# A change to a kernel

A Trainium2 kernel in raw Bass. Each change is traced through the code before it is run; then its result is given, and at the end why.

## The inputs

From the reference program:

~~~python
kernel_name = 'mk_xattn_ffn_d1_seqx_r4_43d380'
~~~

The reference program's inputs, by name, type and shape:

~~~text
x: float32 [4, 512, 512]
ctx_512: float32 [4, 512, 128]
L0_xattn_W_k: float32 [128, 128]
L0_xattn_b_k: float32 [128]
L0_xattn_ln_gamma: float32 [512]
L0_xattn_ln_beta: float32 [512]
L0_ffn_Wg: float32 [8, 512, 512]
L0_ffn_Wu: float32 [8, 512, 512]
L0_ffn_Wd: float32 [8, 512, 512]
L0_ffn_Ga: float32 [2, 512, 64]
L0_ffn_Gb: float32 [2, 64, 512]
L0_ffn_Ua: float32 [2, 512, 64]
L0_ffn_Ub: float32 [2, 64, 512]
L0_ffn_Da: float32 [2, 512, 64]
L0_ffn_Db: float32 [2, 64, 512]
L0_ffn_Wr: float32 [512, 8]
L0_ffn_temperature: float32 [1]
~~~

## The kernel

This version passes the check below. Parts that the changes do not touch are left out, as marked.

~~~python
import math
from contextlib import ExitStack
import concourse.bass as bass
from concourse import mybir
B, S, D = 4, 512, 512
C = 128
E, F, R = 8, 512, 64
P = 128
KT = D // P
FT = F // P
TT = S // P
NBLK = B
LORA_EXPERTS = 2
POSITIONS = E
# ... lines 15 to 17 left out
EARLIER = FT
UNIT_CREDIT = 2
# ... lines 20 to 29 left out
OUT_BANK = [0, 1]
SIM_BANK = [2, 3, 0, 1]
STEPS = 2 * (POSITIONS - 1)
SWAP = POSITIONS - 1
GATE, UP = 0, 1
BANK_B, BANK_C = 1, 2
COMBO = {1: 2, 2: 3, 3: 7, 4: 1, 5: 4, 6: 5, 7: 6}
C12, C11, C22, C21 = 0, 1, 2, 3
DOWN_ORDER = (0, 2, 1, 3)
LORA_JOBS = ((0, 2), (0, 0), (0, 1), (1, 2), (1, 0), (1, 1))
HALF = S // 2
FIRST, SECOND, WHOLE = slice(0, HALF), slice(HALF, S), slice(0, S)
def xattn_ffn_kernel(nc, x, xT, ctxT, wkT, bk, gamma, beta, wg, wu, wd, loraT, lora, wr, temperature, out):
# ... lines 43 to 47 left out
    with ExitStack() as ctx:
        def sb(name, shape, dt=fp32):
            return ctx.enter_context(nc.sbuf_tensor(name, shape, dt))
        def sem(name):
            return ctx.enter_context(nc.semaphore(name))
# ... lines 53 to 55 left out
        def at(name, kb, shape, dt=fp32):
            return nc.alloc_sbuf_tensor_at(name, shape, dt, offset=arena_at + int(kb * KB))
        xacc = at("xacc", 0, [P, B * TT * D])
        xT_hi = at("xT_hi", 32, [P, B * KT * S], f32r)
        xT_lo = at("xT_lo", 64, [P, B * KT * S], f32r)
# ... lines 61 to 67 left out
        mid = at("mid", 188, [P, 2, S])
        zt = at("zt", 192, [P, TT, S])
        lora_a, lora_b, lora_w = (at(name, kb, shape) for name, kb, shape in
# ... lines 71 to 77 stand in the diff
        t3_sum = at("t3_sum", 64 + 8, [P, 2 * S])
        piece = [at(f"piece{i}", kb, [P, 8, 2 * P]) for i, kb in enumerate((48, 120, 56))]
        piece_lo = [at(f"piece_lo{i}", kb, [P, 8, 2 * P], f32r) for i, kb in enumerate((48, 120, 56))]
# ... lines 81 to 84 left out
        mids = [at(f"mids{h}", kb, [P, FT, S]) for h, kb in enumerate((176, 152))]
        mids_lo = [at(f"mids_lo{h}", kb, [P, FT, S], f32r) for h, kb in enumerate((176, 152))]
        mids_hi = [at(f"mids_hi{h}", kb, [P, FT, S], f32r) for h, kb in enumerate((168, 144))]
        gates = [at(f"gates{m}", kb, [P, 4, S]) for m, kb in enumerate((192, 184))]
        p5_sb = sb("p5_sb", [P, S])
        u2_sb = at("u2_sb", 80, [P, 2, 2048])[:, :, 1792:2048]
# ... lines 91 to 97 stand in the diff
        wr_sb = sb("wr_sb", [P, KT, E])
        temp_sb = sb("temp_sb", [P, 1])
        inv_temp = sb("inv_temp", [P, 1])
# ... lines 101 to 103 left out
        fold = sb("fold", [2 * E, E])
# ... lines 105 to 125 left out
        def in_raw(first, n):
            return w_raw[:, :, :, :].rearrange("p m k c -> p (m k c)")[:, first * 512:(first + n) * 512]
        x_cols = in_raw(0, 4).rearrange("p (k i) -> p k i", k=4)
        kv = in_raw(4, 1).rearrange("p (j d) -> p j d", j=4)
# ... lines 130 to 136 stand in the diff
        ident = in_raw(10, 1)[:, 2 * C:2 * C + P]
        gamma_sb = in_raw(11, 1)
        tiles = ctx.enter_context(nc.psum_tensor("tiles", [P, 4, 512], fp32))
        gate_up = ctx.enter_context(nc.psum_tensor("gate_up", [P, 4, 512], fp32))
# ... lines 141 to 158 left out
        lora_hi = sem("lora_hi")
        lora_a_split_done = sem("lora_a_split_done")
        lora_b_split_done = sem("lora_b_split_done")
# ... lines 162 to 178 left out
        sim_mm = sem("sim_mm")
# ... lines 180 to 184 left out
        x2_ready = sem("x2_ready")
        xT_hi_ready = sem("xT_hi_ready")
        xT_lo_ready = sem("xT_lo_ready")
        logitsT_mm = sem("logitsT_mm")
        logitsT_read = sem("logitsT_read")
        logits_mm = sem("logits_mm")
# ... lines 191 to 197 left out
        hi_made = sem("hi_made")
        lo_made = sem("lo_made")
# ... lines 200 to 212 stand in the diff
        piece_summed = sem("piece_summed")
        piece_hi_made = sem("piece_hi_made")
# ... lines 215 to 218 left out
        p_mm = [None] + [sem(f"p{i}_mm") for i in range(1, 8)]
# ... lines 220 to 225 left out
        mids_hi_made = sem("mids_hi_made")
        mids_lo_made = sem("mids_lo_made")
        d_mm = sem("d_mm")
        d_added = sem("d_added")
        merged_stored = sem("merged_stored")
        def reach(eng, s, count):
            if not isinstance(count, int) or count > 0:
                eng.wait_ge(s, count)
        def tile_of(a, t):
# ... lines 235 to 240 stand in the diff
            return xT[:, a * KT * S:(a + 1) * KT * S].rearrange("p (k i) -> p k i", k=KT)
        def expert_of(k):
            s = 1 + k % SWAP
# ... lines 244 to 247 left out
        def x_operand(i, kt):
            cols = slice(kt * S, (kt + 1) * S)
            if i in (4, 5, 6):
                return tx_hi[:, i - 4, cols], tx_lo[:, i - 4, cols]
            first = {1: 0, 2: 2, 7: KT, 3: KT + 2}[i] + kt
            cols = slice(first * S, (first + 1) * S)
# ... lines 254 to 260 left out
        def _(sp):
# ... lines 262 to 270 left out
            def load_next_piece(j):
                if j < 4 * STEPS:
                    sp.wait_ge(p_mm[4], j - 2)
                    load_piece(j)
            def load_wd(k):
                sp.dma_start(wd_raw[:, :, :], weights_of(k, 2).rearrange("(k p) f -> p k f", p=P)).then_inc(wd_loaded, 16)
            def load_lora(job):
                e, m = LORA_JOBS[job]
                for rows in (slice(0, R), slice(R, 2 * R)):
                    sp.dma_start(lora_a[rows, :], loraT[m, e, :, :]).then_inc(lora_loaded, 16)
                    sp.dma_start(lora_b[rows, :], lora[m, e, :, :]).then_inc(lora_loaded, 16)
                sp.dma_start(lora_w[:, :, :], (wg, wu, wd)[m][e, :, :].rearrange("(k p) f -> p k f", p=P)).then_inc(lora_loaded, 16)
            def store_merged(job):
                e, m = LORA_JOBS[job]
                sp.wait_ge(lora_added, 2 * job + 2)
                sp.dma_start(merged[e, m, :, :].rearrange("(k p) f -> p k f", p=P), lora_w[:, :, :]).then_inc(merged_stored, 16)
# ... lines 287 to 313 left out
            for a in range(2, B):
                sp.wait_ge(kv_mm, 2 * a)
# ... lines 316 to 361 stand in the diff
        @block.gpsimd
        def _(pool):
# ... lines 364 to 366 left out
            nc.gpsimd.memset(fold[:, :], 0.0).then_inc(consts_made, 1)
# ... lines 368 to 370 left out
            nc.gpsimd.affine_select(out=below[:, :, :], in_=below[:, :, :], compare_op=ALU.is_gt, fill=0.0,
                                    base=0, pattern=[[1, E], [-1, E]], channel_multiplier=0).then_inc(masks_made, 1)
            for i in range(2):
                nc.gpsimd.affine_select(out=fold[:, :], in_=fold[:, :], compare_op=ALU.not_equal, fill=1.0,
                                        base=-i * E, pattern=[[-1, E]], channel_multiplier=1).then_inc(masks_made, 1)
# ... lines 376 to 386 left out
            def low_part(n, f, tokens=WHOLE):
                pool.wait_ge(hi_made, n * FT + f + 1 + EARLIER)
                if tokens == WHOLE:
                    pool.wait_ge(down_mm, n * TT + BLOCK_CREDIT)
                nc.gpsimd.tensor_tensor(mid_lo[:, f, tokens], mid[:, f % 2, tokens], plain(mid_hi[:, f, tokens]),
                                        ALU.subtract).then_inc(lo_made, 1)
            def first_gate_up_low_parts(pieces):
                for f in pieces:
                    cols = slice(f * P, (f + 1) * P)
                    pool.wait_ge(w_hi_made, f + 1)
                    for m in range(2):
                        ins = nc.gpsimd.tensor_tensor(w_lo[:, m, :, cols], first_raw(m)[:, :, cols],
                                                      plain(w_hi[:, m, :, cols]), ALU.subtract)
                    ins.then_inc(w_gu_ready, 1)
            def first_down_low_part(k):
                pool.wait_ge(w_hi_made, 5)
# ... lines 403 to 425 stand in the diff
            half_inverse_root(0, 2)
            first_gate_up_low_parts((1, 2, 3))
            for f in range(FT):
# ... lines 429 to 432 left out
            def first_expert(n, tokens=WHOLE):
# ... lines 434 to 436 left out
                low_part(n, 2, tokens)
                inverse_root(n + 1, 2)
                low_part(n, 3, tokens)
# ... lines 440 to 467 stand in the diff
            act.dma_start(bk_col[:, :], bk.rearrange("(d o) -> d o", o=1)).then_inc(bk_loaded, 16)
            act.wait_ge(consts_made, 4)
            nc.scalar.activation(half_less_center[:, :], neg_half[:, 0:1], ACT.Copy, scale=2 * GOLDEN_CENTER - 1)\
              .then_inc(center_made, 1)
            def split_gate_up(g, f, src):
                cols = slice(f * P, (f + 1) * P)
                for m in range(2):
                    ins = nc.scalar.activation(w_hi[:, m, :, cols], src(m)[:, :, cols], ACT.Copy)
                ins.then_inc(w_hi_made, 1)
            def split_down(src):
                nc.scalar.activation(w_hi[:, 2, :, :], src(2), ACT.Copy).then_inc(w_hi_made, 1)
            def raw(m):
                return w_raw[:, m, :, :]
            def unit(n, f, tokens=WHOLE):
# ... lines 482 to 527 left out
            def lora_high_parts(q):
                act.wait_ge(lora_loaded, 80 * q + 80)
                nc.scalar.activation(lora_a_split[:, :], lora_a[:, :], ACT.Copy).then_inc(lora_hi, 1)
                nc.scalar.activation(lora_b_hi[:, :], lora_b[:, :], ACT.Copy).then_inc(lora_hi, 1)
# ... lines 532 to 577 left out
            first_expert(B - 2, False)
            unit(B - 1, 0)
# ... lines 580 to 586 stand in the diff
                if j < 4 * STEPS:
                    act.wait_ge(piece_summed, 4 * j + 4)
                    nc.scalar.activation(piece_hi[j % 3][:, :, :], piece[j % 3][:, 1:8, :], ACT.Copy)\
                       .then_inc(piece_hi_made, 1)
            def wd_high_part(k):
                act.wait_ge(wd_loaded, 16 * k + 16)
                nc.scalar.activation(wd_hi[:, :, :], wd_raw[:, :, :], ACT.Copy).then_inc(wd_hi_made, 1)
            def copy_p1(j):
                act.wait_ge(p_mm[1], j + 1)
                reach(act, c_made[C11], j)
                nc.scalar.activation(s1_sb[:, :], gate_bank(j), ACT.Copy).then_inc(s1_made, 1)
            def copy_p5(j):
                act.wait_ge(p_mm[5], j + 1)
                reach(act, c_made[C22], j)
                nc.scalar.activation(p5_sb[:, :], gate_up[:, BANK_B, :], ACT.Copy).then_inc(p5_made, 1)
            def copy_u2(j):
                act.wait_ge(p_mm[6], j + 1)
                reach(act, c_made[C12], j)
                nc.scalar.activation(u2_sb, rows_of(gate_bank(j)), ACT.Copy).then_inc(u2_made, 1)
            def gate_silu(k, m, c):
                j = 4 * k + m
                if c == C21:
                    act.wait_ge(p_mm[4], j + 1)
                    nc.scalar.activation(gates[m][:, c, :], gate_bank(j), ACT.Silu).then_inc(gates_made, 1)
                else:
                    act.wait_ge(c_made[c], j + 1)
                    nc.scalar.activation(gates[m][:, c, :], gates[m][:, c, :], ACT.Silu).then_inc(gates_made, 1)
            def mid_high_part(k, m, c):
# ... lines 615 to 701 stand in the diff
        def _(dve):
            dve.sem_inc(mid_made, UNIT_CREDIT)
# ... lines 704 to 780 left out
            def add_attention(a, ts=range(TT)):
                for t in ts:
# ... lines 783 to 785 left out
                    nc.vector.scalar_tensor_tensor(tile_of(a, t), zt[:, t, :], rsum[:, t:t + 1], tile_of(a, t),
                                                   ALU.mult, ALU.add).then_inc(x2_ready, 1)
            def ln2_stats(a):
                dve.wait_ge(x2_ready, a * TT + TT)
                set_eps(2, 0, LN_EPS)
                for t in range(TT):
                    nc.vector.bn_stats(bn[:, t, :], tile_of(a, t)).then_inc(bn_done[2], 1)
# ... lines 793 to 799 stand in the diff
                nc.vector.tensor_scalar(z[:, :, :], banks[:, 3, 0:TT * E].rearrange("p (t e) -> p t e", t=TT),
                                        1.0, None, ALU.mult).then_inc(logits_read, 1)
            def router(a):
                count = [0]
                def step(ins):
                    ins.then_inc(router_dve, 1)
                    count[0] += 1
                    dve.wait_ge(router_dve, a * ROUTER_STEPS + count[0])
# ... lines 808 to 837 left out
            def unit(n, f, tokens=WHOLE):
                u = n * FT + f + EARLIER
                dve.wait_ge(silu_made, u + 1)
                dve.wait_ge(lo_made, u - 1 + UNIT_CREDIT)
                nc.vector.tensor_tensor(mid[:, f % 2, tokens], silu[:, f % 2, tokens], gate_up[:, 2 * (f % 2) + 1, tokens],
                                        ALU.mult).then_inc(mid_made, 1)
# ... lines 844 to 862 left out
            def lora_a_low_part(job):
                dve.wait_ge(lora_hi, 2 * job + 2)
                nc.vector.tensor_tensor(lora_a_split[R:2 * R, :], lora_a[R:2 * R, :], plain(lora_a_split[R:2 * R, :]),
                                        ALU.subtract).then_inc(lora_a_split_done, 1)
            def add_lora(job):
                dve.wait_ge(lora_mm, job + 1)
                for h in range(2):
                    part = lora_w[:, 2 * h:2 * h + 2, :]
                    nc.vector.tensor_tensor(part, part, tiles[:, 2 * h:2 * h + 2, :], ALU.add).then_inc(lora_added, 1)
# ... lines 872 to 883 left out
            def piece_low_part(j):
                if j >= 4 * STEPS:
                    return
                dve.wait_ge(piece_hi_made, j + 1)
                for first, last in ((1, 5), (5, 8)):
                    ins = nc.vector.tensor_tensor(piece_lo[j % 3][:, first:last, :], piece[j % 3][:, first:last, :],
                                                  plain(piece_hi[j % 3][:, first - 1:last - 1, :]), ALU.subtract)
                ins.then_inc(piece_ready, 1)
            def wd_low_part(k):
                dve.wait_ge(wd_hi_made, k + 1)
                for h in range(2):
                    part = slice(2 * h, 2 * h + 2)
                    ins = nc.vector.tensor_tensor(wd_lo[:, part, :], wd_raw[:, part, :], plain(wd_hi[:, part, :]),
                                                  ALU.subtract)
                ins.then_inc(wd_ready, 1)
# ... lines 899 to 919 left out
            def make_mid(k, m, c):
# ... lines 921 to 923 left out
                if c == C21:
                    dve.wait_ge(p_mm[4], j + 1)
                    nc.vector.tensor_tensor(target, gates[m][:, c, :], gate_bank(j), ALU.mult).then_inc(mids_made, 1)
                else:
                    dve.wait_ge(c_made[c], j + 1)
                    nc.vector.tensor_tensor(target, gates[m][:, c, :], target, ALU.mult).then_inc(mids_made, 1)
            def add_down(k, h):
                b, s = 2 * (k // SWAP) + h, 1 + k % SWAP
                for t in range(TT):
                    dve.wait_ge(d_mm, 8 * k + 4 * h + t + 1)
                    nc.vector.scalar_tensor_tensor(tile_of(b, t), tiles[:, t, :],
                                                   rw[:, (b * TT + t) * E + s:(b * TT + t) * E + s + 1], tile_of(b, t),
# ... lines 936 to 949 stand in the diff
              .then_inc(ctx_centered_made, 1)
            dve.wait_ge(kv_mm, 1)
            nc.vector.tensor_scalar(kv, gate_up[:, 2, :].rearrange("p (j d) -> p j d", j=4), 1.0 / S, None, ALU.mult)\
# ... lines 953 to 955 left out
            nc.vector.reciprocal(inv_temp[:, :], temp_sb[:, :]).then_inc(inv_temp_made, 1)
# ... lines 957 to 1021 left out
                accumulate(n, n, 0)
# ... lines 1023 to 1141 stand in the diff
            def three_passes(dst, w_h, w_l, x_h, x_l, first, last):
                nc.tensor.matmul(dst, w_h, x_h, start=first, stop=False)
                nc.tensor.matmul(dst, w_h, x_l, start=False, stop=False)
                return nc.tensor.matmul(dst, w_l, x_h, start=False, stop=last)
            def project_kv(a):
                pe.wait_ge(ctx_centered_made, a + 1)
                for j in range(4):
                    ins = nc.tensor.matmul(gate_up[:, 2, j * C:(j + 1) * C], ctx_centered[:, j * P:(j + 1) * P], wkT_sb,
                                           start=True, stop=True)
                ins.then_inc(kv_mm, 1)
            def project_kvT(a):
                nc.tensor.matmul(gate_up[:, 3, :], wkT_sb, ctxT_sb, start=True, stop=True).then_inc(kv_mm, 1)
            def transpose_tile(dst, src):
                for k in range(KT):
                    ins = nc.tensor.transpose(dst[:, k * P:(k + 1) * P], src[:, k * P:(k + 1) * P], ident[:, :])
# ... lines 1157 to 1164 left out
            def scores(a, t):
                pe.wait_ge(kvT_ready, a + 1)
                pe.wait_ge(outT_ready, 2 * a + (1 if t < 2 else 2))
                nc.tensor.matmul(tiles[:, SIM_BANK[t], :], outT[:, t * P:(t + 1) * P], kvT, start=True, stop=True)\
                  .then_inc(sim_mm, 1)
# ... lines 1170 to 1172 left out
            def route(a, banks):
                for k in range(KT):
                    nc.tensor.matmul(banks[0:2 * E, 2, :], wr_split[:, k, :], block_of(xT_hi, a)[:, k, :],
                                     start=(k == 0), stop=False)
                    ins = nc.tensor.matmul(banks[0:2 * E, 2, :], wr_split[:, k, :], block_of(xT_lo, a)[:, k, :],
                                           start=False, stop=(k == KT - 1))
                ins.then_inc(logitsT_mm, 1)
# ... lines 1180 to 1186 stand in the diff
                pe.wait_ge(mid_made, n * FT + f - 1 + EARLIER + UNIT_CREDIT)
                p = f % 2
                cols = slice(f * P, (f + 1) * P)
# ... lines 1190 to 1227 left out
            def product(j, i, dst, first=False, last=False):
                hi, lo = piece_hi[j % 3], piece_lo[j % 3]
                for kt in range(2):
# ... lines 1231 to 1235 left out
                    ins = nc.tensor.matmul(dst, w_h, x_l, start=False, stop=last and kt == 1, skip_group_check=True)
                ins.then_inc(p_mm[i], 1)
            def fourth(j):
                pe.wait_ge(c_made[C22], j + 1)
                product(j, 4, gate_bank(j), last=True)
            def quad(j, pending):
# ... lines 1242 to 1245 left out
                if j >= 2:
                    before = j - 2
                    if before % 4 < 2:
                        pe.wait_ge(gates_made, 8 * (before // 4) + 4 * (before % 4) + 4)
# ... lines 1250 to 1262 stand in the diff
                pe.wait_ge(s1_made, j + 1)
# ... lines 1264 to 1289 stand in the diff
                if r == 0:
                    pe.wait_ge(acc_done, B * TT + BLOCK_CREDIT)
                if h == 0 and k < len(LORA_JOBS):
                    pe.wait_ge(lora_added, 2 * k + 2)
                for i, f in enumerate(DOWN_ORDER):
                    pe.wait_ge(mids_lo_made, 8 * k + 2 * i + 2 - h)
                    for t in range(TT):
# ... lines 1297 to 1299 left out
                        ins = three_passes(tiles[:, t, :], mids_hi[h][:, f, toks], mids_lo[h][:, f, toks],
# ... lines 1301 to 1431 left out
~~~

## The check

Each version is built for the chip and then run in the instruction-level simulator with its race detector on. The run must end, and the outputs must be finite and agree with the reference within bounds. A version can fail by a data race, a semaphore race, a deadlock, NaN or inf, wrong values, a read of memory that it has not written, or a refusal by the build. The simulator fills memory that was never written with NaN and refuses most reads of bytes that still belong to an earlier tile. The race detector takes semaphore waits and drains, with what follows from them, as order. Queue order serves between TensorE's matmuls and transposes, except in the row-tile case below; on another engine it does not order a compute instruction's write after an earlier compute instruction's read, whatever the distance. It also counts as data races, when nothing orders them, two engines on one PSUM bank and 32-partition quadrant, reads included; two matmuls from different row tiles of one tiling mode into one bank and quadrant; and two Pool instructions in which different Q7 cores both read or both write the same 16 partitions, the cores being counted from each operand's start partition. A wait on an engine's compute instruction covers its earlier compute instructions. Most reads of SBUF or PSUM bytes last written under another tensor's name are refused, padding included.

## Change 1, to the kernel above

~~~diff
--- before.py
+++ after.py
@@ -71,7 +71,9 @@
                                   (("lora_a", 16, [P, S]), ("lora_b", 20, [P, S]), ("lora_w", 24, [P, 4, S])))
         lora_a_split, lora_b_hi, lora_b_lo = (at(name, kb, [P, S], f32r) for name, kb in
                                               (("lora_a_split", 18), ("lora_b_hi", 22), ("lora_b_lo", 20)))
-        x_sums = at("x_sums", 16, [P, 4, 2 * S])
+        x_back = at("x_back", 16, [P, 4, 2 * S])
+        xT_hi_again = at("xT_hi_again", 32, [P, B * KT * S])
+        xT_lo_again = at("xT_lo_again", 64, [P, B * KT * S])
         tx_hi = at("tx_hi", 96, [P, 3, 2 * S], f32r)
         tx_lo = at("tx_lo", 108, [P, 3, 2 * S], f32r)
         tx_sum = at("tx_sum", 108, [P, 3, 2 * S])
@@ -91,7 +93,8 @@
         beta_at = nc.sbuf_base + (-nc.sbuf_base) % 32
         beta_sb = sb("beta_sb", [P, S])
         s1_sb = nc.alloc_sbuf_tensor_at("s1_sb", [P, S], fp32, offset=beta_at)
-        x_spill = nc.dram_tensor("x_spill", [2, P, KT * S], fp32, kind="Internal").ap()
+        x_spill = nc.dram_tensor("x_spill", [2, 2, P, KT * S], fp32, kind="Internal").ap()
+        x21_spill = nc.dram_tensor("x21_spill", [P, 2 * S], fp32, kind="Internal").ap()
         acc_spill = nc.dram_tensor("acc_spill", [P, 2 * TT * D], fp32, kind="Internal").ap()
         merged = nc.dram_tensor("merged", [LORA_EXPERTS, 3, 512, 512], fp32, kind="Internal").ap()
         bk_col = sb("bk_col", [P, 1])
@@ -130,7 +133,8 @@
         kvT = in_raw(5, 1)
         ctxT_sb = in_raw(6, 1)
         outT = in_raw(7, 1)
-        logitsT = in_raw(8, 1)[0:2 * E, :]
+        logitsT_early = in_raw(8, 1)[0:2 * E, :]
+        logitsT_last = in_raw(4, 1)[0:2 * E, :]
         ctx_centered = in_raw(9, 1)
         xn = [x_cols[:, t, :] for t in range(TT)]
         wkT_sb = in_raw(10, 1)[:, C:2 * C]
@@ -200,13 +204,14 @@
         down_mm = sem("down_mm")
         acc_done = sem("acc_done")
         stored = sem("stored")
-        x_staged = sem("x_staged")
         x_stored = sem("x_stored")
+        x21_stored = sem("x21_stored")
+        x_back_loaded = sem("x_back_loaded")
+        x_again = sem("x_again")
         sums_made = sem("sums_made")
         t_made = sem("t_made")
         t_hi_made = sem("t_hi_made")
         x_ready = sem("x_ready")
-        x_sums_loaded = sem("x_sums_loaded")
         acc_stored = sem("acc_stored")
         acc_loaded = sem("acc_loaded")
         piece_loaded = [sem(f"piece_loaded{i}") for i in range(3)]
@@ -235,6 +240,8 @@
             return xacc[:, bass.ds((a * TT + t) * D, D)]
         def plain(ap):
             return ap.bitcast(fp32)
+        def logitsT_of(a):
+            return logitsT_last if a == B - 1 else logitsT_early
         def first_raw(m):
             return first_raw_all[:, (1 + m) * KT * S:(2 + m) * KT * S].rearrange("p (k i) -> p k i", k=KT)
         def block_of(xT, a):
@@ -316,46 +323,80 @@
                 load_context(a)
                 sp.wait_ge(transposed, (a - 1) * TT)
                 load_xT(a)
-            sp.wait_ge(x_staged, TT)
-            sp.dma_start(x_spill[0, :, :], zt[:, :, :].rearrange("p t c -> p (t c)")).then_inc(x_stored, 16)
+            def store_x(a):
+                sp.wait_ge(xT_lo_ready, (a + 1) * TT)
+                for part, xT_part in enumerate((xT_hi, xT_lo)):
+                    sp.dma_start(x_spill[a - 2, part, :, :], plain(xT_part[:, a * KT * S:(a + 1) * KT * S])).then_inc(x_stored, 16)
+            def quadrant(b, part, first):
+                return x_spill[b, part, :, first * S:(first + 2) * S]
+            def load_back(slot, source):
+                sp.dma_start(x_back[:, slot, :], source).then_inc(x_back_loaded, 16)
+            def load_again(b, first, product):
+                sp.wait_ge(p_mm[product], 4 * SWAP)
+                cols = slice((b * KT + first) * S, (b * KT + first + 2) * S)
+                for part, xT_part in enumerate((xT_hi_again, xT_lo_again)):
+                    sp.dma_start(xT_part[:, cols], quadrant(b, part, first)).then_inc(x_again, 16)
+            store_x(B - 2)
             sp.wait_ge(gu_mm, EARLIER + (B - 1) * FT)
+            sp.wait_ge(x_stored, 32)
             load_piece(0)
-            sp.wait_ge(x_staged, 2 * TT)
-            sp.dma_start(x_spill[1, :, :], zt[:, :, :].rearrange("p t c -> p (t c)")).then_inc(x_stored, 16)
+            store_x(B - 1)
             sp.wait_ge(gu_mm, EARLIER + B * FT)
             load_piece(1)
+            sp.wait_ge(x_stored, 64)
             load_piece(2)
             sp.wait_ge(acc_done, BLOCK_CREDIT + B * TT)
             load_wd(0)
             sp.dma_start(acc_spill, xacc[:, 2 * TT * D:]).then_inc(acc_stored, 16)
+            load_next_piece(3)
             sp.wait_ge(acc_stored, 16)
-            for k in range(STEPS):
+            load_lora(0)
+            load_next_piece(4)
+            load_next_piece(5)
+            store_merged(0)
+            for k in range(1, STEPS):
                 if k < len(LORA_JOBS):
-                    reach(sp, merged_stored, 16 * k)
+                    sp.wait_ge(merged_stored, 16 * k)
                     load_lora(k)
                 if k == SWAP - 1:
                     sp.wait_ge(merged_stored, 16 * len(LORA_JOBS))
-                    sp.wait_ge(x_stored, 32)
-                    for h in range(2):
-                        sp.dma_start(x_sums[:, 2 * h:2 * h + 2, :].rearrange("p g c -> p (g c)"), x_spill[h, :, :])\
-                          .then_inc(x_sums_loaded, 16)
-                if k > 0:
-                    load_next_piece(4 * k + 2)
+                    load_back(0, quadrant(1, 0, 0))
+                    load_back(1, quadrant(1, 1, 0))
+                    load_back(2, quadrant(0, 0, 2))
+                    load_back(3, quadrant(0, 1, 2))
+                load_next_piece(4 * k + 2)
                 if k == SWAP:
                     sp.wait_ge(d_mm, 8 * k)
                     load_wd(k)
                     for i in range(2 * TT):
                         store_out(i, 8 * (k - 1) + i + 1)
-                    sp.wait_ge(x_ready, 11)
+                    sp.wait_ge(x_ready, 8)
                     sp.dma_start(xacc[:, 2 * TT * D:], acc_spill).then_inc(acc_loaded, 16)
                 load_next_piece(4 * k + 3)
+                if k == SWAP - 1:
+                    sp.wait_ge(sums_made, 6)
+                    load_back(1, quadrant(0, 0, 0))
+                    load_back(3, quadrant(0, 1, 0))
+                    sp.dma_start(x21_spill, x_back[:, 2, :]).then_inc(x21_stored, 16)
                 load_next_piece(4 * k + 4)
-                if k not in (0, SWAP):
+                if k == SWAP - 1:
+                    sp.wait_ge(sums_made, 7)
+                    sp.wait_ge(x21_stored, 16)
+                    load_back(3, quadrant(1, 0, 2))
+                    load_back(2, quadrant(1, 1, 2))
+                if k != SWAP:
                     sp.wait_ge(d_mm, 8 * k)
                     load_wd(k)
+                if k == SWAP - 1:
+                    sp.wait_ge(sums_made, 8)
+                    load_back(2, x21_spill)
                 load_next_piece(4 * k + 5)
                 if k < len(LORA_JOBS):
                     store_merged(k)
+                if k == SWAP - 1:
+                    load_again(0, 0, 1)
+                    load_again(1, 2, 3)
+                    load_again(0, 2, 2)
             for i in range(2 * TT):
                 store_out(2 * TT + i, 8 * (STEPS - 1) + i + 1)
             sp.wait_ge(stored, 16 * B * TT)
@@ -403,23 +444,6 @@
                 ins = nc.gpsimd.tensor_tensor(w_lo[:, 2, k, :], first_raw(2)[:, k, :], plain(w_hi[:, 2, k, :]), ALU.subtract)
                 if k == FT - 1:
                     ins.then_inc(w_d_ready, 1)
-            def lora_b_low_part(job):
-                pool.wait_ge(lora_hi, 2 * job + 2)
-                nc.gpsimd.tensor_tensor(lora_b_lo[:, :], lora_b[:, :], plain(lora_b_hi[:, :]), ALU.subtract)\
-                  .then_inc(lora_b_split_done, 1)
-            def stage(a):
-                for k in range(KT):
-                    nc.gpsimd.tensor_tensor(zt[:, k, :], plain(block_of(xT_hi, a)[:, k, :]), plain(block_of(xT_lo, a)[:, k, :]),
-                                            ALU.add).then_inc(x_staged, 1)
-            def x_sum(to, a, first):
-                cols = slice((a * KT + first) * S, (a * KT + first + 2) * S)
-                nc.gpsimd.tensor_tensor(tx_sum[:, to, :], plain(xT_hi[:, cols]), plain(xT_lo[:, cols]), ALU.add)\
-                  .then_inc(sums_made, 1)
-            def mid_low_part(k, m, c):
-                pool.wait_ge(mids_hi_made, 8 * k + 4 * m + c + 1)
-                h, f = 1 if c in (C12, C22) else 0, m if c in (C12, C11) else m + 2
-                nc.gpsimd.tensor_tensor(mids_lo[h][:, f, :], mids[h][:, f, :], plain(mids_hi[h][:, f, :]), ALU.subtract)\
-                  .then_inc(mids_lo_made, 1)
             half_inverse_root(0, 1)
             half_inverse_root(1, 1)
             first_gate_up_low_parts((0,))
@@ -440,28 +464,8 @@
             first_expert(0, SECOND)
             for n in range(1, B - 1):
                 first_expert(n)
-            pool.wait_ge(x2_ready, B * TT)
-            stage(B - 2)
-            pool.wait_ge(xT_lo_ready, B * TT)
-            pool.wait_ge(x_stored, 16)
-            stage(B - 1)
-            low_part(B - 1, 0)
-            low_part(B - 1, 1)
-            pool.wait_ge(transposed, B * TT)
-            pool.wait_ge(logits_mm, B)
-            x_sum(0, 1, 0)
-            x_sum(1, 0, 0)
-            low_part(B - 1, 2)
-            x_sum(2, 1, 2)
-            low_part(B - 1, 3)
-            pool.wait_ge(t_made, 2)
-            x_sum(0, 0, 2)
-            for k in range(STEPS):
-                if k < len(LORA_JOBS):
-                    lora_b_low_part(k)
-                for m in range(2):
-                    for c in (C12, C11, C22, C21):
-                        mid_low_part(k, m, c)
+            for f in range(FT):
+                low_part(B - 1, f)
         @block.scalar
         def _(act):
             act.dma_start(wkT_sb, wkT).then_inc(wk_loaded, 16)
@@ -580,7 +584,7 @@
             unit(B - 1, 1)
             router_functions(B - 1)
             unit(B - 1, 2)
-            def t_high_part(to, source, i, made):
+            def t_high_part(to, source, made):
                 act.wait_ge(t_made, made)
                 nc.scalar.activation(to, source, ACT.Copy).then_inc(t_hi_made, 1)
             def piece_high_part(j):
@@ -615,87 +619,86 @@
                 act.wait_ge(mids_made, 8 * k + 4 * m + c + 1)
                 h, f = 1 if c in (C12, C22) else 0, m if c in (C12, C11) else m + 2
                 nc.scalar.activation(mids_hi[h][:, f, :], mids[h][:, f, :], ACT.Copy).then_inc(mids_hi_made, 1)
+            t_high_part(tx_hi[:, 1, :], tx_sum[:, 1, :], 1)
             unit(B - 1, 3)
+            t_high_part(xT_hi[:, KT * S:KT * S + 2 * S], t3_sum[:, :], 2)
+            act.wait_ge(logits_mm, B)
+            t_high_part(tx_hi[:, 2, :], tx_sum[:, 2, :], 3)
+            t_high_part(tx_hi[:, 0, :], tx_sum[:, 0, :], 4)
             piece_high_part(0)
-            t_high_part(tx_hi[:, 1, :], tx_sum[:, 1, :], 5, 1)
-            t_high_part(xT_hi[:, KT * S:KT * S + 2 * S], t3_sum[:, :], 7, 2)
-            t_high_part(tx_hi[:, 2, :], tx_sum[:, 2, :], 6, 3)
-            t_high_part(tx_hi[:, 0, :], tx_sum[:, 0, :], 4, 4)
-            act.wait_ge(x_staged, 2 * TT)
+            piece_high_part(1)
+            act.wait_ge(x_stored, 64)
             for k in range(STEPS):
                 j = 4 * k
+                lora = k < len(LORA_JOBS)
                 if k == SWAP:
-                    act.wait_ge(x_sums_loaded, 32)
                     mid_high_part(k - 1, 1, C12)
                     mid_high_part(k - 1, 1, C11)
+                    act.wait_ge(p_mm[5], j)
+                    t_high_part(tx_hi[:, 1, :], x_back[:, 1, :], 5)
                     mid_high_part(k - 1, 1, C22)
-                    act.wait_ge(p_mm[1], j)
-                    nc.scalar.activation(xT_hi[:, 0:2 * S], x_sums[:, 0, :], ACT.Copy).then_inc(t_hi_made, 1)
+                    act.wait_ge(p_mm[6], j)
+                    t_high_part(tx_hi[:, 2, :], x_back[:, 3, :], 7)
+                    mid_high_part(k - 1, 1, C21)
+                    act.wait_ge(p_mm[7], j)
+                    t_high_part(xT_hi[:, KT * S:KT * S + 2 * S], x_back[:, 0, :], 6)
+                    act.wait_ge(p_mm[4], j)
+                    t_high_part(tx_hi[:, 0, :], x_back[:, 2, :], 8)
                     piece_high_part(j + 1)
-                    t_high_part(tx_hi[:, 1, :], tx_sum[:, 1, :], 5, 5)
-                    t_high_part(tx_hi[:, 2, :], tx_sum[:, 2, :], 6, 6)
-                    act.wait_ge(p_mm[3], j)
-                    nc.scalar.activation(xT_hi[:, (KT + 2) * S:2 * KT * S], x_sums[:, 3, :], ACT.Copy).then_inc(t_hi_made, 1)
-                    act.wait_ge(p_mm[2], j)
-                    nc.scalar.activation(xT_hi[:, 2 * S:KT * S], x_sums[:, 1, :], ACT.Copy).then_inc(t_hi_made, 1)
-                    t_high_part(xT_hi[:, KT * S:KT * S + 2 * S], t3_sum[:, :], 7, 7)
-                    mid_high_part(k - 1, 1, C21)
-                    t_high_part(tx_hi[:, 0, :], tx_sum[:, 0, :], 4, 8)
+                if k in (0, SWAP):
+                    copy_p1(j)
+                    copy_p5(j)
+                    copy_u2(j)
+                    for c in (C12, C11, C22):
+                        gate_silu(k, 0, c)
+                    copy_p1(j + 1)
                     piece_high_part(j + 2)
-                elif k == 0:
-                    piece_high_part(1)
-                else:
-                    mid_high_part(k - 1, 1, C12)
-                copy_p1(j)
-                if k not in (0, SWAP):
-                    mid_high_part(k - 1, 1, C11)
-                    mid_high_part(k - 1, 1, C22)
-                copy_p5(j)
-                if k not in (0, SWAP):
-                    piece_high_part(j + 1)
-                    mid_high_part(k - 1, 1, C21)
-                copy_u2(j)
-                for c in (C12, C11, C22):
-                    gate_silu(k, 0, c)
-                if k != SWAP:
-                    piece_high_part(j + 2)
-                if k in (0, SWAP):
-                    copy_p1(j + 1)
                     copy_p5(j + 1)
                     gate_silu(k, 0, C21)
                     copy_u2(j + 1)
+                    wd_high_part(k)
                     for c in (C12, C11, C22):
                         gate_silu(k, 1, c)
-                    piece_high_part(j + 3)
-                    if k < len(LORA_JOBS):
-                        lora_high_parts(k)
                     copy_p1(j + 2)
                     copy_p5(j + 2)
                     gate_silu(k, 1, C21)
                     copy_u2(j + 2)
+                    piece_high_part(j + 3)
+                    if lora:
+                        lora_high_parts(k)
                 else:
-                    gate_silu(k, 0, C21)
+                    mid_high_part(k - 1, 1, C12)
+                    copy_p1(j)
+                    mid_high_part(k - 1, 1, C11)
+                    copy_p5(j)
+                    mid_high_part(k - 1, 1, C22)
+                    copy_u2(j)
+                    mid_high_part(k - 1, 1, C21)
+                    piece_high_part(j + 1)
+                    for c in (C12, C11, C22, C21):
+                        gate_silu(k, 0, c)
+                    piece_high_part(j + 2)
                     copy_p1(j + 1)
                     copy_p5(j + 1)
+                    copy_u2(j + 1)
                     piece_high_part(j + 3)
-                    copy_u2(j + 1)
                     for c in (C12, C11, C22, C21):
                         gate_silu(k, 1, c)
-                    if k < len(LORA_JOBS):
+                    if lora:
                         lora_high_parts(k)
                     copy_p1(j + 2)
                     copy_p5(j + 2)
+                    copy_u2(j + 2)
                     piece_high_part(j + 4)
-                    copy_u2(j + 2)
-                wd_high_part(k)
+                    wd_high_part(k)
                 for c in (C12, C11, C22):
                     mid_high_part(k, 0, c)
                 copy_p1(j + 3)
                 copy_p5(j + 3)
+                copy_u2(j + 3)
+                mid_high_part(k, 0, C21)
                 if k in (0, SWAP):
                     piece_high_part(j + 4)
-                mid_high_part(k, 0, C21)
-                copy_u2(j + 3)
             for c in (C12, C11, C22, C21):
                 mid_high_part(STEPS - 1, 1, c)
         @block.vector
@@ -793,7 +796,7 @@
                 spread(2, mv3, a, 1.0, LN_EPS)
             def read_logitsT(a, banks):
                 dve.wait_ge(logitsT_mm, a + 1)
-                nc.vector.tensor_scalar(logitsT, banks[0:2 * E, 2, :], inv_temp[0:2 * E, 0:1], None, ALU.mult)\
+                nc.vector.tensor_scalar(logitsT_of(a), banks[0:2 * E, 2, :], inv_temp[0:2 * E, 0:1], None, ALU.mult)\
                   .then_inc(logitsT_read, 1)
             def read_logits(a, banks):
                 dve.wait_ge(logits_mm, a + 1)
@@ -936,14 +939,25 @@
                                                    ALU.mult, ALU.add).then_inc(d_added, 1)
             def difference(to, left, right):
                 nc.vector.tensor_tensor(to, left, right, ALU.subtract).then_inc(t_made, 1)
-            def x_low_half(count, to, source, hi):
-                dve.wait_ge(t_hi_made, count)
+            def t_low_part(made, to, source, hi):
+                dve.wait_ge(t_hi_made, made)
                 nc.vector.tensor_tensor(to, source, plain(hi), ALU.subtract).then_inc(x_ready, 1)
-            def t_low_part(count, i):
-                if i == 7:
-                    x_low_half(count, xT_lo[:, KT * S:KT * S + 2 * S], t3_sum[:, :], xT_hi[:, KT * S:KT * S + 2 * S])
-                else:
-                    x_low_half(count, tx_lo[:, i - 4, :], tx_sum[:, i - 4, :], tx_hi[:, i - 4, :])
+            t3 = slice(KT * S, KT * S + 2 * S)
+            def x_sum(to, a, first):
+                cols = slice((a * KT + first) * S, (a * KT + first + 2) * S)
+                nc.vector.tensor_tensor(tx_sum[:, to, :], plain(xT_hi[:, cols]), plain(xT_lo[:, cols]), ALU.add)\
+                  .then_inc(sums_made, 1)
+            def back_sum(to, other, loaded):
+                dve.wait_ge(x_back_loaded, 16 * loaded)
+                nc.vector.tensor_tensor(x_back[:, to, :], x_back[:, to, :], x_back[:, other, :], ALU.add).then_inc(sums_made, 1)
+            def mid_low_part(k, m, c):
+                dve.wait_ge(mids_hi_made, 8 * k + 4 * m + c + 1)
+                h, f = 1 if c in (C12, C22) else 0, m if c in (C12, C11) else m + 2
+                nc.vector.tensor_tensor(mids_lo[h][:, f, :], mids[h][:, f, :], plain(mids_hi[h][:, f, :]), ALU.subtract)\
+                  .then_inc(mids_lo_made, 1)
+            def lora_b_low_part(job):
+                nc.vector.tensor_tensor(lora_b_lo[:, :], lora_b[:, :], plain(lora_b_hi[:, :]), ALU.subtract)\
+                  .then_inc(lora_b_split_done, 1)
             context_sum(0)
             dve.wait_ge(ctx_sum_made, 1)
             nc.vector.tensor_scalar(ctx_centered, ctxT_sb, float(S), neg_ctx_sum[:, 0:1], ALU.mult, ALU.add)\
@@ -1023,119 +1037,153 @@
             first_expert(0, True, SECOND)
             first_expert(1, True)
             first_expert(B - 2, False)
+            dve.wait_ge(sim_mm, B * TT)
+            x_sum(0, 1, 0)
+            x_sum(1, 0, 0)
+            dve.wait_ge(sums_made, 2)
+            difference(tx_sum[:, 1, :], tx_sum[:, 0, :], tx_sum[:, 1, :])
             unit(B - 1, 0)
             read_logitsT(B - 1, tiles)
+            dve.wait_ge(transposed, B * TT)
+            x_sum(2, 1, 2)
+            dve.wait_ge(sums_made, 3)
+            difference(t3_sum[:, :], tx_sum[:, 2, :], tx_sum[:, 0, :])
             unit(B - 1, 1)
+            dve.wait_ge(t_made, 2)
+            difference(tx_sum[:, 2, :], tx_sum[:, 2, :], tx_sum[:, 1, :])
             read_logits(B - 1, tiles)
+            x_sum(0, 0, 2)
             router(B - 1)
             unit(B - 1, 2)
-            piece_sums(0)
-            dve.wait_ge(sums_made, 2)
-            difference(tx_sum[:, 1, :], tx_sum[:, 0, :], tx_sum[:, 1, :])
-            unit(B - 1, 3)
-            piece_low_part(0)
-            dve.wait_ge(sums_made, 3)
-            difference(t3_sum[:, :], tx_sum[:, 2, :], tx_sum[:, 0, :])
-            dve.wait_ge(t_made, 1)
-            difference(tx_sum[:, 2, :], tx_sum[:, 2, :], tx_sum[:, 1, :])
-            t_low_part(1, 5)
             dve.wait_ge(sums_made, 4)
             dve.wait_ge(t_made, 3)
             difference(tx_sum[:, 0, :], tx_sum[:, 0, :], tx_sum[:, 2, :])
-            t_low_part(3, 6)
-            t_low_part(2, 7)
-            t_low_part(4, 4)
+            piece_sums(0)
+            t_low_part(1, tx_lo[:, 1, :], tx_sum[:, 1, :], tx_hi[:, 1, :])
+            unit(B - 1, 3)
+            t_low_part(3, tx_lo[:, 2, :], tx_sum[:, 2, :], tx_hi[:, 2, :])
+            t_low_part(2, xT_lo[:, t3], t3_sum[:, :], xT_hi[:, t3])
+            t_low_part(4, tx_lo[:, 0, :], tx_sum[:, 0, :], tx_hi[:, 0, :])
+            piece_low_part(0)
             piece_sums(1)
+            piece_low_part(1)
             dve.wait_ge(rw_ready, B)
             accumulate(B - 1, B - 1, 0)
-            piece_low_part(1)
             for k in range(STEPS):
                 j = 4 * k
+                lora = k < len(LORA_JOBS)
                 if k > 0:
                     combine(k - 1, UP, 1, C22)
                     make_mid(k - 1, 1, C11)
+                    mid_low_part(k - 1, 1, C12)
                     make_mid(k - 1, 1, C22)
+                    mid_low_part(k - 1, 1, C11)
+                if k == SWAP:
+                    dve.wait_ge(x_back_loaded, 16 * 9)
+                    dve.wait_ge(t_made, 7)
+                    difference(x_back[:, 2, :], x_back[:, 2, :], x_back[:, 3, :])
+                    mid_low_part(k - 1, 1, C22)
+                    make_mid(k - 1, 1, C21)
+                    t_low_part(5, tx_lo[:, 1, :], x_back[:, 1, :], tx_hi[:, 1, :])
+                    t_low_part(6, tx_lo[:, 2, :], x_back[:, 3, :], tx_hi[:, 2, :])
+                    mid_low_part(k - 1, 1, C21)
+                    t_low_part(7, xT_lo[:, t3], x_back[:, 0, :], xT_hi[:, t3])
                     piece_sums(j + 1)
-                if k == SWAP:
-                    dve.wait_ge(x_sums_loaded, 32)
-                    dve.wait_ge(p_mm[5], j)
-                    difference(tx_sum[:, 1, :], x_sums[:, 2, :], x_sums[:, 0, :])
-                    dve.wait_ge(p_mm[6], j)
-                    dve.wait_ge(t_made, 5)
-                    difference(tx_sum[:, 2, :], x_sums[:, 3, :], tx_sum[:, 1, :])
-                    dve.wait_ge(p_mm[7], j)
-                    difference(t3_sum[:, :], x_sums[:, 3, :], x_sums[:, 2, :])
+                    t_low_part(8, tx_lo[:, 0, :], x_back[:, 2, :], tx_hi[:, 0, :])
+                    piece_low_part(j + 1)
+                    add_down(k - 1, 0)
+                    add_down(k - 1, 1)
+                elif k > 0:
+                    mid_low_part(k - 1, 1, C22)
                     make_mid(k - 1, 1, C21)
-                    dve.wait_ge(t_made, 6)
-                    difference(tx_sum[:, 0, :], x_sums[:, 1, :], tx_sum[:, 2, :])
-                    piece_low_part(j + 1)
-                    x_low_half(5, xT_lo[:, 0:2 * S], x_sums[:, 0, :], xT_hi[:, 0:2 * S])
-                    t_low_part(6, 5)
-                    t_low_part(7, 6)
-                    x_low_half(8, xT_lo[:, (KT + 2) * S:2 * KT * S], x_sums[:, 3, :], xT_hi[:, (KT + 2) * S:2 * KT * S])
-                    x_low_half(9, xT_lo[:, 2 * S:KT * S], x_sums[:, 1, :], xT_hi[:, 2 * S:KT * S])
-                    t_low_part(10, 7)
-                    t_low_part(11, 4)
-                    add_down(k - 1, 0)
+                    piece_sums(j + 1)
+                if k in (0, SWAP):
+                    for c in (C12, C11, C22):
+                        combine(k, GATE, 0, c)
                     piece_sums(j + 2)
                     piece_low_part(j + 2)
-                    add_down(k - 1, 1)
-                elif k > 0:
-                    make_mid(k - 1, 1, C21)
+                    combine(k, GATE, 1, C12)
+                    combine(k, GATE, 1, C11)
+                    wd_low_part(k)
+                    combine(k, GATE, 1, C22)
+                    piece_sums(j + 3)
+                    if lora:
+                        lora_a_low_part(k)
+                        lora_b_low_part(k)
+                    combine(k, UP, 0, C12)
+                    piece_low_part(j + 3)
+                else:
+                    combine(k, GATE, 0, C12)
+                    mid_low_part(k - 1, 1, C21)
+                    combine(k, GATE, 0, C11)
+                    combine(k, GATE, 0, C22)
                     piece_low_part(j + 1)
-                if k == 0:
-                    dve.wait_ge(lo_made, UNIT_CREDIT + EARLIER + B * FT)
-                for c in (C12, C11, C22):
-                    combine(k, GATE, 0, c)
-                if k != SWAP:
                     piece_sums(j + 2)
                     piece_low_part(j + 2)
-                if k not in (0, SWAP):
+                    if k == SWAP - 1:
+                        back_sum(0, 1, 4)
+                        back_sum(2, 3, 4)
                     if k == SWAP + 1:
                         dve.wait_ge(acc_loaded, 16)
                     add_down(k - 1, 0)
                     piece_sums(j + 3)
+                    combine(k, GATE, 1, C12)
+                    combine(k, GATE, 1, C11)
                     piece_low_part(j + 3)
-                for c in (C12, C11, C22):
-                    combine(k, GATE, 1, c)
-                if k in (0, SWAP):
-                    piece_sums(j + 3)
-                    piece_low_part(j + 3)
-                    if k < len(LORA_JOBS):
+                    combine(k, GATE, 1, C22)
+                    if k == SWAP - 1:
+                        back_sum(1, 3, 6)
+                        dve.wait_ge(sums_made, 7)
+                        difference(x_back[:, 1, :], x_back[:, 0, :], x_back[:, 1, :])
+                        back_sum(3, 2, 8)
+                        dve.wait_ge(sums_made, 8)
+                        difference(x_back[:, 0, :], x_back[:, 3, :], x_back[:, 0, :])
+                        dve.wait_ge(t_made, 6)
+                        difference(x_back[:, 3, :], x_back[:, 3, :], x_back[:, 1, :])
+                    add_down(k - 1, 1)
+                    if lora:
                         lora_a_low_part(k)
-                else:
-                    add_down(k - 1, 1)
+                        lora_b_low_part(k)
                     piece_sums(j + 4)
-                    if k < len(LORA_JOBS):
-                        lora_a_low_part(k)
-                    piece_low_part(j + 4)
+                    combine(k, UP, 0, C12)
                 if k == 0:
                     dve.wait_ge(down_mm, BLOCK_CREDIT + B * TT)
-                else:
-                    dve.wait_ge(d_mm, 8 * k)
-                combine(k, UP, 0, C12)
                 combine(k, UP, 0, C11)
                 make_mid(k, 0, C12)
                 combine(k, UP, 0, C22)
                 make_mid(k, 0, C11)
+                mid_low_part(k, 0, C12)
                 make_mid(k, 0, C22)
-                if k < len(LORA_JOBS):
-                    add_lora(k)
-                wd_low_part(k)
+                mid_low_part(k, 0, C11)
                 if k in (0, SWAP):
+                    if lora:
+                        add_lora(k)
+                    mid_low_part(k, 0, C22)
                     piece_sums(j + 4)
-                make_mid(k, 0, C21)
-                if k in (0, SWAP):
+                    make_mid(k, 0, C21)
                     piece_low_part(j + 4)
+                else:
+                    piece_low_part(j + 4)
+                    mid_low_part(k, 0, C22)
+                    wd_low_part(k)
+                    if lora:
+                        add_lora(k)
+                    make_mid(k, 0, C21)
                 combine(k, UP, 1, C12)
+                mid_low_part(k, 0, C21)
                 combine(k, UP, 1, C11)
                 make_mid(k, 1, C12)
-            combine(STEPS - 1, UP, 1, C22)
-            make_mid(STEPS - 1, 1, C11)
-            make_mid(STEPS - 1, 1, C22)
-            make_mid(STEPS - 1, 1, C21)
-            add_down(STEPS - 1, 0)
-            add_down(STEPS - 1, 1)
+            k = STEPS - 1
+            combine(k, UP, 1, C22)
+            make_mid(k, 1, C11)
+            mid_low_part(k, 1, C12)
+            make_mid(k, 1, C22)
+            mid_low_part(k, 1, C11)
+            mid_low_part(k, 1, C22)
+            make_mid(k, 1, C21)
+            mid_low_part(k, 1, C21)
+            add_down(k, 0)
+            add_down(k, 1)
         @block.tensor
         def _(pe):
             pe.sem_inc(down_mm, BLOCK_CREDIT)
@@ -1180,7 +1228,7 @@
             def logits(a, banks):
                 pe.wait_ge(logitsT_read, a + 1)
                 for t in range(TT):
-                    ins = nc.tensor.matmul(banks[:, 3, t * E:(t + 1) * E], logitsT[:, t * P:(t + 1) * P], fold[:, :],
+                    ins = nc.tensor.matmul(banks[:, 3, t * E:(t + 1) * E], logitsT_of(a)[:, t * P:(t + 1) * P], fold[:, :],
                                            start=True, stop=True)
                 ins.then_inc(logits_mm, 1)
             def unit(n, b, f, tokens=WHOLE, tiles_made=None):
@@ -1250,13 +1298,13 @@
                     else:
                         pe.wait_ge(mids_made, 8 * (before // 4) + 4 * (before % 4 - 2) + 4)
                 if swap:
-                    pe.wait_ge(x_ready, 5)
+                    pe.wait_ge(x_again, 32)
                 product(j, 1, gate_bank(j), first=True)
                 reach(pe, c_made[C12], j)
                 if start:
                     pe.wait_ge(x_ready, 1)
                 if swap:
-                    pe.wait_ge(x_ready, 6)
+                    pe.wait_ge(x_ready, 5)
                 product(j, 5, gate_up[:, BANK_B, :], first=True)
                 if pending:
                     fourth(j - 1)
@@ -1264,26 +1312,26 @@
                 if start:
                     pe.wait_ge(x_ready, 2)
                 if swap:
-                    pe.wait_ge(x_ready, 7)
+                    pe.wait_ge(x_ready, 6)
                 product(j, 6, gate_bank(j))
                 pe.wait_ge(p5_made, j + 1)
                 if swap:
-                    pe.wait_ge(x_ready, 8)
+                    pe.wait_ge(x_again, 64)
                 product(j, 3, gate_up[:, BANK_B, :], last=True)
                 reach(pe, c_made[C11], j)
                 if swap:
-                    pe.wait_ge(x_ready, 9)
+                    pe.wait_ge(x_again, 96)
                 product(j, 2, gate_up[:, BANK_C, :], first=True, last=True)
                 pe.wait_ge(u2_made, j + 1)
                 if start:
                     pe.wait_ge(x_ready, 3)
                 if swap:
-                    pe.wait_ge(x_ready, 10)
+                    pe.wait_ge(x_ready, 7)
                 product(j, 7, gate_bank(j))
                 if start:
                     pe.wait_ge(x_ready, 4)
                 if swap:
-                    pe.wait_ge(x_ready, 11)
+                    pe.wait_ge(x_ready, 8)
             def down_half(k, h, pending):
                 pe.wait_ge(wd_ready, k + 1)
                 r = 2 * k + h
~~~

### Trace

1. The diff, hunk by hunk.
- Arena: `x_sums` becomes `x_back` (16 KB offset, four slots of 2*S fp32). `xT_hi_again` (offset 32) and `xT_lo_again` (offset 64) are new fp32 names.
- DRAM: `x_spill` becomes [2, 2, P, KT*S], and `x21_spill` is new.
- `logitsT` splits into early (`in_raw(8)`) and last (`in_raw(4)`, the bytes of `kv`).
- Semaphores: `x_staged` and `x_sums_loaded` go; `x21_stored`, `x_back_loaded`, `x_again` arrive.
- SP: hi and lo of blocks 2 and 3 are spilled, then reloaded through `load_back` and `load_again`.
- Pool: staging, sums, `mid_low_part` and `lora_b_low_part` leave.
- ACT: new order, with sources in `x_back`.
- DVE: takes over the Pool work, and `back_sum` is new.
- PE: swap waits become `x_again` 32/64/96 and `x_ready` 5..8.

2. Spill before overwrite. `store_x(2)` waits `xT_lo_ready` 12 and gives `x_stored` 32, and `load_piece(0)` waits 32. Piece 0 covers KB 48..56, which is block 2 of `xT_hi` (32+16). Piece 2 covers 56..64, block 3, and waits `x_stored` 64. Piece 1 sits at 120, outside both. The two piece loads are therefore ordered after the spills. The `piece_hi` offsets stand in lines left out, so `piece_high_part(1)`, which precedes ACT's wait on 64, cannot be judged.

3. `lora_*` bytes against `x_back`. KB 16..32 hold lora until job 5. At k=6 the SP waits `merged_stored` 96, which is 6*16, before `load_back(0, ...)`. All six stores have landed by then, and every slot is DMA-written under the name `x_back` before DVE reads it.

4. `x_back_loaded` counts. Four loads give 64, and `back_sum(0, 1, 4)` waits 64. Early sums are four, so the two `back_sum` calls bring `sums_made` to 6. SP waits 6 and loads slots 1 and 3 (96, matched by the argument 6). It then waits `sums_made` 7 and `x21_stored` 16 and loads slots 3 and 2 (128, argument 8). It waits 8 and loads slot 2 (144 = 16*9). Each later load is issued only after DVE consumed the earlier total, so no different increment can meet these waits.

5. Slot arithmetic at k=6. Slot 0 is block 1's first half, slot 2 is block 0's second half, slot 1 block 0's first half, slot 3 block 1's second half. The `difference` calls make t_made 5 (slot 1 = 0-1), 6 (slot 0 = 3-0) and 7 (slot 3 = 3-1). Is slot 0 written at 6 while the difference at 5 still reads it? `dve.wait_ge(sums_made, 8)` waits on a later DVE instruction, which covers the earlier one. The write of slot 3 follows the wait on `t_made` 6. The last one, slot 2 = 2-3, waits 144 and `t_made` 7. These agree with the first-half formulas and ACT's made counts 5, 7, 6, 8.

6. Could the new DVE waits at k=6 deadlock? `back_sum(1, 3, 6)` needs loads SP issues after `load_next_piece(27)` and `sums_made` 6. Pieces 26 and 27 are already loading. `back_sum(3, 2, 8)` sits behind `load_next_piece(28)`, which waits `p_mm[4]` 26, that is `fourth(25)`. That needs `c_made[C22]` 26, made by `combine(k, GATE, 1, C22)`, earlier in DVE order. No circular dependence appears in the printed lines.

7. Early sums on DVE. `x_sum(0, 0, 2)` overwrites `tx_sum` 0, read by the difference that made `t_made` 2. `dve.wait_ge(t_made, 2)` stands before it. The write of `tx_sum` 2 follows the same wait. `t_low_part` writes `tx_lo` 1, `tx_lo` 2 and `tx_lo` 0 in place of `tx_sum` after ACT's counts 1, 3, 4. Each of those bytes is then last written as `tx_lo`, the name PE reads.

8. `logitsT_last` shares `kv`'s region through the same `w_raw` tensor, so no name changes. DVE passes `sim_mm` 16 first, but the last reader of `kv` stands in lines left out.

9. `load_again` destination. `load_again(0, 0, 1)` waits `p_mm[1]` 28, so products 1 of quads 0..27 are finished. It writes `xT_part[:, cols]` with `xT_part` being `xT_hi_again` or `xT_lo_again`. Columns are (0*4+0)*512 to 1024. The others are (1*4+2)*512 = 3072..4096 and (0*4+2)*512 = 1024..2048. The DMA is fp32 to fp32, so no cast is asked of SP.

10. Who reads those bytes, and under what name? `product(j, 1, ...)` goes through `x_operand`, where i=1 gives `first = 0 + kt` and columns 0..1024 of the block tensors. Its return line is left out, but the function is untouched by the diff. The names `xT_hi_again` and `xT_lo_again` first appear in this diff and are used only in the tuple in `load_again`, so `x_operand` cannot return them. The t3 half for i=7 is written as `xT_hi[:, KT * S:...]` and `xT_lo[:, t3]`, beside it in the same dictionary, which fixes the read name as `xT_hi`/`xT_lo`.

11. Does anything rewrite columns 0..1024 as `xT_hi` between the reload and quad 28? The removed ACT lines did: `nc.scalar.activation(xT_hi[:, 0:2 * S], x_sums[:, 0, :], ...)`, with `x_low_half` for `xT_lo`. Both are gone. Of the x operands, the new `k == SWAP` branch writes only the t3 columns, `tx_hi` and, on DVE, `tx_lo`. At quad 28, `pe.wait_ge(x_again, 32)` lets product 1 read bytes whose last writer was `xT_hi_again`. The check refuses such a read even though the values are right. Elsewhere the printed aliases (`piece_lo`, `tx_lo`, `mids_lo`) are rewritten under the name that is read.

12. `x_again` itself. Six DMAs share it, and SP gates the later ones only on `p_mm[3]` and `p_mm[2]` reaching 28, both in quad 27. Nothing orders the second pair after the first pair has landed. The Trainium skill's page on DMA says completion is not FIFO per issuing engine, and that in-flight DMAs sharing one semaphore can fill another's count. So 32 could be met by increments from the second pair, a second fault of the semaphore kind.

13. Weighing. The name mismatch is certain on every schedule at product 1 of quad 28. The shared count is possible only if later loads overlap the first pair, though a detector that reasons on order alone could report it at the wait just before. The certain one ranks first. The forecast is a refused read of `xT_hi` bytes last written as `xT_hi_again`.

Verdict before the run: it reads memory that it has not written, or goes out of bounds (chance of passing: 10 in 100).

### Result

The version failed with a semaphore race.

~~~text
SemaphoreRace: PE (I-7926) waits for semaphore $178 x_again >= 32, which can be met by SP (I-305) (incremented it to 16), SP (I-306) (incremented it to 32) and also by SP (I-311) (incremented it to 80), SP (I-312) (incremented it to 96): on hardware the wait may pass after either.
~~~

## Trying a fix

Step 12 found it: PE's wait for 32 counts I-305 and I-306, the first pair, but I-311 and I-312, the third, can fill it too. The repair waits for all 96; because of step 11's name mismatch, ACT waits and rewrites the bytes as `xT_hi` and `xT_lo`.

~~~diff
--- before.py
+++ after.py
@@ -209,4 +209,5 @@
         x_back_loaded = sem("x_back_loaded")
         x_again = sem("x_again")
+        x_again_made = sem("x_again_made")
         sums_made = sem("sums_made")
         t_made = sem("t_made")
@@ -635,4 +636,9 @@
                     mid_high_part(k - 1, 1, C12)
                     mid_high_part(k - 1, 1, C11)
+                    act.wait_ge(x_again, 96)
+                    for first in (0, KT + 2, 2):
+                        cols = slice(first * S, (first + 2) * S)
+                        nc.scalar.activation(xT_hi[:, cols], xT_hi_again[:, cols], ACT.Copy).then_inc(x_again_made, 1)
+                        nc.scalar.activation(xT_lo[:, cols], xT_lo_again[:, cols], ACT.Copy).then_inc(x_again_made, 1)
                     act.wait_ge(p_mm[5], j)
                     t_high_part(tx_hi[:, 1, :], x_back[:, 1, :], 5)
@@ -1299,5 +1305,5 @@
                         pe.wait_ge(mids_made, 8 * (before // 4) + 4 * (before % 4 - 2) + 4)
                 if swap:
-                    pe.wait_ge(x_again, 32)
+                    pe.wait_ge(x_again_made, 2)
                 product(j, 1, gate_bank(j), first=True)
                 reach(pe, c_made[C12], j)
@@ -1317,9 +1323,9 @@
                 pe.wait_ge(p5_made, j + 1)
                 if swap:
-                    pe.wait_ge(x_again, 64)
+                    pe.wait_ge(x_again_made, 4)
                 product(j, 3, gate_up[:, BANK_B, :], last=True)
                 reach(pe, c_made[C11], j)
                 if swap:
-                    pe.wait_ge(x_again, 96)
+                    pe.wait_ge(x_again_made, 6)
                 product(j, 2, gate_up[:, BANK_C, :], first=True, last=True)
                 pe.wait_ge(u2_made, j + 1)
~~~

Six loads of 16 give 96, so no other increment can meet ACT's wait. The six in-place copies supply 2, 4 and 6 in order and leave `xT_hi` and `xT_lo` as last writers. The loads need only products of quad 27, so no cycle is expected. One more semaphore is used. Left-out offsets of `piece_hi` and the last reader of `kv` could still hide a fault. Chance of passing: 72 in 100.

The patched version passed the check.

The pass confirms that the waits now have unambiguous counts. It does not show that the copies were needed. The race is cured, with more order than needed: product 1 now waits for all six loads, which gives up the staged hand-over by pairs. "The loads need only products of quad 27" is false: SP first passes earlier waits such as `sp.wait_ge(sums_made, 8)`. The patched version was not run on a chip.

## Why change 1 failed

A partial total on a semaphore shared by DMAs is safe only if every later DMA's increment is ordered after the wait, or after the increments that the wait counted. SP's waits on products of quad 27 give neither order.

The Trainium skill's DMA page supports this: completion is not FIFO per issuing engine, and DMAs in flight that share a semaphore can fill each other's count.

Before the change `x_sums_loaded` was awaited only at 32, the full total of its two loads, and PE's swap waits counted `x_ready`, which DVE alone incremented. On a chip the shared count could let product 1 read columns that have not landed, so harm is possible there too (not run).

The trace in hindsight. Step 12 held the cause, and step 13 ranked it second. Step 13 called the shared count "possible only if later loads overlap the first pair". The detector judges order, so the missing edge is enough on any schedule. `pe.wait_ge(x_again, 32)` also stands directly before `product(j, 1, gate_bank(j), first=True)`, so the wait comes before the read that steps 10 and 11 blame. Step 13 noted that the detector might report "at the wait just before" and still put the read first. Step 12 pointed to the second pair, while the message names the increments to 80 and 96.

The name mismatch of steps 10 and 11 rests on the stated rule about another tensor's name and likely would have come next (not run). The patched version does not have it: ACT's copies rewrite the reloaded columns as `xT_hi` and `xT_lo` before PE reads them. No run tested those copies apart from the new waits, so the pass does not prove that the mismatch would have failed.

To carry over. When several DMAs increment one semaphore and a consumer waits for partial totals, check that each later DMA is ordered after the earlier wait, or after the increments that it counted. If it is not, the race stands at that wait, and can be reported ahead of any fault in the read behind it.
